# Attention pipeline deepened by one stage: value weighting and output projection moved a step later on all five engines, with PSUM banks reassigned

A Trainium2 kernel in raw Bass, reviewed for correctness before it was run.

## The reference

~~~python
import numpy as np
import jax
import jax.numpy as jnp
def _softmax(x, axis=-1):
    return jax.nn.softmax(x, axis=axis)
def _gelu(x):
    return jax.nn.gelu(x, approximate=True)
def _silu(x):
    return jax.nn.silu(x)
def _sigmoid(x):
    return jax.nn.sigmoid(x)
def _layernorm(x, axis=-1, eps=1e-05):
    m = jnp.mean(x, axis=axis, keepdims=True)
    v = jnp.var(x, axis=axis, keepdims=True)
    return (x - m) / jnp.sqrt(v + eps)
def _scatter_add(tgt, idx, src, axis=0):
    return tgt.at[idx].add(src)
def _segment_sum(src, seg, n):
    return jax.ops.segment_sum(src, seg, n)
kernel_name = 'mk_seq_postln_d1_jaxref_r4_1978d0'
def setup_inputs(seed: int=0):
    np.random.seed(seed)
    _w = jnp.asarray
    def _L0_attn_setup():
        import jax, jax.numpy as jnp
        import numpy as np
        import math
        B, S, DM, H = (4, 1024, 256, 16)
        HD = DM // H
        key = jax.random.key(seed)
        ks = jax.random.split(key, 5)
        def xavier(k, shape):
            bound = math.sqrt(6.0 / (shape[0] + shape[1]))
            return jax.random.uniform(k, shape, jnp.float32, -bound, bound)
        return {'x': jax.random.normal(ks[0], (B, S, DM), jnp.float32), 'Wq': xavier(ks[1], (DM, DM)), 'Wk': xavier(ks[2], (DM, DM)), 'Wv': xavier(ks[3], (DM, DM)), 'Wfc': xavier(ks[4], (DM, DM))}
    _L0_attn_in = _L0_attn_setup()
    def _L0_ffn_setup():
        import jax, jax.numpy as jnp
        import numpy as np
        from jax import lax
        B, S, H = (2, 256, 256)
        I = 128
        E = 32
        TOP_K = 4
        N_GROUP = 4
        TOPK_GROUP = 2
        SCALE = 2.5
        N_SHARED = 2
        SH_I = I * N_SHARED
        def _route(tokens, router_weight, router_bias):
            logits = tokens.astype(jnp.float32) @ router_weight.astype(jnp.float32).T
            scores = jax.nn.sigmoid(logits)
            sfc = scores + router_bias[None, :]
            T = tokens.shape[0]
            grp = sfc.reshape(T, N_GROUP, E // N_GROUP)
            group_scores = lax.top_k(grp, 2)[0].sum(-1)
            _, gidx = lax.top_k(group_scores, TOPK_GROUP)
            gmask = jax.nn.one_hot(gidx, N_GROUP, dtype=sfc.dtype).sum(1)
            smask = jnp.broadcast_to(gmask[:, :, None], (T, N_GROUP, E // N_GROUP)).reshape(T, E)
            tmp = jnp.where(smask > 0, sfc, 0.0)
            _, topk_idx = lax.top_k(tmp, TOP_K)
            topk_w = jnp.take_along_axis(scores, topk_idx, axis=1)
            topk_w = topk_w / (topk_w.sum(-1, keepdims=True) + 1e-20)
            topk_w = topk_w * SCALE
            return (topk_idx, topk_w)
        key = jax.random.key(seed)
        ks = jax.random.split(key, 10)
        std = 0.02
        return {'hidden_states': jax.random.normal(ks[0], (B, S, H), jnp.float32), 'router_weight': jax.random.normal(ks[1], (E, H), jnp.float32) * std, 'router_bias': jnp.zeros((E,), jnp.float32), 'gate_w': jax.random.normal(ks[2], (E, I, H), jnp.float32) * std, 'up_w': jax.random.normal(ks[3], (E, I, H), jnp.float32) * std, 'down_w': jax.random.normal(ks[4], (E, H, I), jnp.float32) * std, 'shared_gate_w': jax.random.normal(ks[5], (SH_I, H), jnp.float32) * std, 'shared_up_w': jax.random.normal(ks[6], (SH_I, H), jnp.float32) * std, 'shared_down_w': jax.random.normal(ks[7], (H, SH_I), jnp.float32) * std}
    _L0_ffn_in = _L0_ffn_setup()
    _d = {'L0_attn_x': _L0_attn_in['x'], 'L0_attn_Wq': _L0_attn_in['Wq'], 'L0_attn_Wk': _L0_attn_in['Wk'], 'L0_attn_Wv': _L0_attn_in['Wv'], 'L0_attn_Wfc': _L0_attn_in['Wfc'], 'L0_ffn_router_weight': _L0_ffn_in['router_weight'], 'L0_ffn_router_bias': _L0_ffn_in['router_bias'], 'L0_ffn_gate_w': _L0_ffn_in['gate_w'], 'L0_ffn_up_w': _L0_ffn_in['up_w'], 'L0_ffn_down_w': _L0_ffn_in['down_w'], 'L0_ffn_shared_gate_w': _L0_ffn_in['shared_gate_w'], 'L0_ffn_shared_up_w': _L0_ffn_in['shared_up_w'], 'L0_ffn_shared_down_w': _L0_ffn_in['shared_down_w']}
    _x0 = _d['L0_attn_x']
    _d['L0_attn_x'] = jax.random.normal(jax.random.fold_in(jax.random.key(seed), 1), (4, 1024, 256), dtype=_x0.dtype)
    del _x0
    return _d
def reference(L0_attn_x, L0_attn_Wq, L0_attn_Wk, L0_attn_Wv, L0_attn_Wfc, L0_ffn_router_weight, L0_ffn_router_bias, L0_ffn_gate_w, L0_ffn_up_w, L0_ffn_down_w, L0_ffn_shared_gate_w, L0_ffn_shared_up_w, L0_ffn_shared_down_w):
    def _L0_attn_ref(x, Wq, Wk, Wv, Wfc):
        import jax, jax.numpy as jnp
        import numpy as np
        import math
        B, S, DM, H = (4, 1024, 256, 16)
        HD = DM // H
        b, s, dm = x.shape
        h, hd = (H, dm // H)
        Q = (x @ Wq.T).reshape(b, s, h, hd)
        K = (x @ Wk.T).reshape(b, s, h, hd)
        V = (x @ Wv.T).reshape(b, s, h, hd)
        scores = jnp.einsum('bshd,bstd->bsht', Q, K) / math.sqrt(hd)
        attn = jax.nn.softmax(scores, axis=-1)
        out = jnp.einsum('bsht,bstd->bshd', attn, V).reshape(b, s, dm)
        return out @ Wfc.T
    def _L0_ffn_ref(hidden_states, router_weight, router_bias, gate_w, up_w, down_w, shared_gate_w, shared_up_w, shared_down_w):
        import jax, jax.numpy as jnp
        import numpy as np
        from jax import lax
        B, S, H = (2, 256, 256)
        I = 128
        E = 32
        TOP_K = 4
        N_GROUP = 4
        TOPK_GROUP = 2
        SCALE = 2.5
        N_SHARED = 2
        SH_I = I * N_SHARED
        def _route(tokens, router_weight, router_bias):
            logits = tokens.astype(jnp.float32) @ router_weight.astype(jnp.float32).T
            scores = jax.nn.sigmoid(logits)
            sfc = scores + router_bias[None, :]
            T = tokens.shape[0]
            grp = sfc.reshape(T, N_GROUP, E // N_GROUP)
            group_scores = lax.top_k(grp, 2)[0].sum(-1)
            _, gidx = lax.top_k(group_scores, TOPK_GROUP)
            gmask = jax.nn.one_hot(gidx, N_GROUP, dtype=sfc.dtype).sum(1)
            smask = jnp.broadcast_to(gmask[:, :, None], (T, N_GROUP, E // N_GROUP)).reshape(T, E)
            tmp = jnp.where(smask > 0, sfc, 0.0)
            _, topk_idx = lax.top_k(tmp, TOP_K)
            topk_w = jnp.take_along_axis(scores, topk_idx, axis=1)
            topk_w = topk_w / (topk_w.sum(-1, keepdims=True) + 1e-20)
            topk_w = topk_w * SCALE
            return (topk_idx, topk_w)
        tokens = hidden_states.reshape(-1, H)
        topk_idx, topk_w = _route(tokens, router_weight, router_bias)
        gate_vals = jax.nn.silu(jnp.einsum('th,eih->tei', tokens, gate_w))
        up_vals = jnp.einsum('th,eih->tei', tokens, up_w)
        hidden_vals = gate_vals * up_vals
        expert_out = jnp.einsum('tei,ehi->teh', hidden_vals, down_w)
        sel = jnp.take_along_axis(expert_out, topk_idx[:, :, None], axis=1)
        mixed = (sel * topk_w[:, :, None].astype(sel.dtype)).sum(1)
        mixed = mixed.reshape(hidden_states.shape)
        sg = jax.nn.silu(jnp.einsum('bsh,ih->bsi', hidden_states, shared_gate_w))
        su = jnp.einsum('bsh,ih->bsi', hidden_states, shared_up_w)
        shared = jnp.einsum('bsi,hi->bsh', sg * su, shared_down_w)
        return mixed + shared
    x = L0_attn_x
    x = _layernorm(x + _L0_attn_ref(x, L0_attn_Wq, L0_attn_Wk, L0_attn_Wv, L0_attn_Wfc), axis=-1)
    x = _layernorm(x + _L0_ffn_ref(x, L0_ffn_router_weight, L0_ffn_router_bias, L0_ffn_gate_w, L0_ffn_up_w, L0_ffn_down_w, L0_ffn_shared_gate_w, L0_ffn_shared_up_w, L0_ffn_shared_down_w), axis=-1)
    return x
_drawn_inputs = setup_inputs
def setup_inputs(seed=0):
    import zlib
    import numpy as np
    out = dict(_drawn_inputs(seed))
    spreads = {'L0_ffn_router_bias': (0.0, 0.51)}
    factors = {'L0_ffn_router_weight': 4.564,
     'L0_ffn_gate_w': 3.824,
     'L0_ffn_up_w': 3.778,
     'L0_ffn_down_w': 3.778,
     'L0_ffn_shared_gate_w': 3.405,
     'L0_ffn_shared_up_w': 3.363,
     'L0_ffn_shared_down_w': 3.368}
    for name, (base, spread) in spreads.items():
        noise = np.random.default_rng([zlib.crc32(name.encode()), seed]).standard_normal(out[name].shape)
        drawn = base * np.exp(spread * noise) if base else spread * noise
        out[name] = jnp.asarray(drawn.astype(out[name].dtype))
    for name, factor in factors.items():
        out[name] = (out[name] * factor).astype(out[name].dtype)
    return out
~~~

## The kernel before

This version passed the check below.

Parts that the change does not touch are left out, as marked.

~~~python
from contextlib import ExitStack
import concourse.bass as bass
from concourse import mybir
F32 = mybir.dt.float32
BF16 = mybir.dt.bfloat16
U32 = mybir.dt.uint32
I32 = mybir.dt.int32
ALU = mybir.AluOpType
ACT = mybir.ActivationFunctionType
AX = mybir.AxisListType.X
P = 128
NTOK, DM = 4096, 256
NT = NTOK // P
KC = DM // P
NH = 16
HD = DM // NH
NE, EI = 32, 128
TOPK, NGROUP = 4, 4
GSZ = NE // NGROUP
SHI = 256
SCALE = 2.5
EPS = 1e-5
CT = 512
CH = NTOK // CT
TPC = CT // P
SLOT = 8
GRP = CT // SLOT
QB, KB = 2, 4
HALF = 2
SUP = GRP // 4 // HALF
ROW = DM + 8
ID, WT = DM, DM + 1
FILL_ACT, FILL_SP = 10, 20
QUAD = 4
MAXTILES = NTOK * TOPK // P + NE - 1
EBITS = 5
assert NE == 1 << EBITS
SLOTS = 2 * P
PADS = SLOTS + SLOTS // QUAD
REGION = NTOK + P
XROWS = NE * REGION + QUAD * P
NOWHERE = 1 << 18
assert MAXTILES + QUAD <= SLOTS
class Tile:
    def __init__(self, pair, par, ways=2):
        self.pair, self.par, self.ways, self.n = pair, par, ways, pair * ways + par
    def ago(self, k):
# ... lines 48 to 54 left out
def each_step(eng, first, last, lead, lag, body, ways=2, unroll=2):
# ... lines 56 to 63 left out
    for s in range(hi, last + 1):
        body(Tile(s // ways, s % ways, ways))
def chunk(n):
    return 0 <= n < CH
def build(nc, xT, x, wqkv, wfc, wr, rbias, wsgu, wsd, wgu, wd, out):
    xs = nc.dram_tensor("expert_rows", [XROWS, ROW], F32).ap()
    z = nc.dram_tensor("pick_rows", [TOPK * NTOK, DM], F32).ap()
    q_slots = nc.dram_tensor("q_slots", [CH, SLOT, DM, GRP], F32).ap()
    k_slots = nc.dram_tensor("k_slots", [CH, SLOT, DM, GRP], F32).ap()
    v_slots = nc.dram_tensor("v_slots", [CH, SLOT, DM, GRP], F32).ap()
    o_slots = nc.dram_tensor("o_slots", [CH, SLOT, DM, GRP], F32).ap()
    with ExitStack() as ctx:
        def sb(name, shape, dt=F32):
            return ctx.enter_context(nc.sbuf_tensor(name, shape, dt))
        def bank(name):
            return ctx.enter_context(nc.psum_tensor(name, [P, 512], F32))
        def sem(name):
            return ctx.enter_context(nc.semaphore(name))
# ... lines 82 to 118 left out
        PT = over(wgu_sb, 14336, HALF, 512)
        O_sb = over(wgu_sb, 15360, HD * GRP)
        xT_sb = [over(wd_sb, i * 1024, KC, CT) for i in range(2)]
        QT = over(wd_sb, 2048, KC, CT)
        KT = over(wd_sb, 3072, KC, CT)
        VT = over(wd_sb, 4096, KC, CT)
        OT = [over(wd_sb, 5120 + i * 1024, KC, CT) for i in range(2)]
        WD_EARLY, GU_EARLY = 5120 // DM, 6144 // (KC * 2 * EI)
# ... lines 127 to 192 left out
        DWAYS = 4
# ... lines 194 to 198 left out
        SEMS = """xT_loaded0 xT_loaded1 x_loaded0 x_loaded1 qkv_w small_w big_w consts pads cast zeros bits masks
# ... lines 200 to 209 left out
        S = {name: sem(name) for name in SEMS}
# ... lines 211 to 217 left out
        NSMALL = 5 * 16
        NCONST = 13
        NBIG = 5
        QUADS = PADS + NE
# ... lines 222 to 237 left out
        def _(sp):
            def load_xT(n):
                if n >= 2:
                    sp.wait_ge(S["proj_ready"], 6 * (n - 1))
                sp.dma_start(xT_sb[n % 2][:, :, :], xT[n * P:(n + 1) * P, :].rearrange("p (k t) -> p k t", k=KC))\
                    .then_inc(xT_loaded[n % 2], 16)
            def load_x(n):
                if n >= 2:
                    sp.wait_ge(S["res_ready"], 2 * (n - 1))
                sp.dma_start(x_sb[n % 2][:, :, :],
                             x[n * CT:(n + 1) * CT, :].rearrange("(k p) c -> p k c", p=P))\
                    .then_inc(x_loaded[n % 2], 16)
            def write_slots(dram, tensor, n, done, landed):
                sp.wait_ge(S["evac"], 6 * n + done)
                for hh in range(KC):
                    sp.dma_start(slot_rows(dram, n)[hh * P:(hh + 1) * P],
# ... lines 254 to 263 left out
            def read_k(n):
                sp.wait_ge(S["k_wr"], 32 * (n + 1))
                rows = k_slots[n].rearrange("t (d h) g -> (t d) (h g)", d=HD)
                for t in range(SLOT):
                    sp.dma_start(K2[t * HD:(t + 1) * HD, (t % KB) * 1024:(t % KB + 1) * 1024],
                                 rows[t * HD:(t + 1) * HD, :]).then_inc(S["k_rd"], 16)
            def read_v(n):
                sp.wait_ge(S["v_wr"], 32 * (n + 1))
                if n:
                    sp.wait_ge(S["o_ready"], 2 * n)
                rows = v_slots[n].rearrange("t (j d) g -> (t j) (d g)", d=HD)
                for c in range(KB):
                    sp.dma_start(V2[c * 32:(c + 1) * 32, c * 1024:(c + 1) * 1024],
                                 rows[c * 32:(c + 1) * 32, :]).then_inc(S["v_rd"], 16)
            def write_o(n):
                sp.wait_ge(S["o_copied"], 2 * (n + 1))
                sp.dma_start(o_slots[n].rearrange("t (h d) g -> (t h) (d g)", d=HD), O_sb).then_inc(S["o_wr"], 16)
            def read_o(n):
                sp.wait_ge(S["o_wr"], 16 * (n + 1))
                if n >= 2:
                    sp.wait_ge(S["y_ready"], 2 * (n - 1))
                for hh in range(KC):
                    sp.dma_start(OT[n % 2][:, hh, :].rearrange("p (t g) -> p t g", t=SLOT),
                                 slot_rows(o_slots, n)[hh * P:(hh + 1) * P]).then_inc(S["o_rd"], 16)
            load_xT(0)
            sp.dma_start(wqkv_sb[:, :, :], wqkv).then_inc(S["qkv_w"], 16)
            for s in range(CH + 1):
                a, p = s, s - 1
                if chunk(a + 1):
                    load_xT(a + 1)
                if s == 0:
                    for dst, src in ((wfc_sb[:, :, :], wfc), (wr_sb[:, :, :], wr), (wsgu_sb[:, :, :], wsgu),
                                     (wsd_sb[:, :, :], wsd), (bias_sb[:, :], rbias)):
                        sp.dma_start(dst, src).then_inc(S["small_w"], 16)
                    sp.wait_ge(S["zeros"], 3)
                if chunk(p):
                    load_x(p)
                if chunk(a):
                    write_slots(q_slots, QT, a, 2, S["q_wr"])
                    write_slots(k_slots, KT, a, 4, S["k_wr"])
                    write_slots(v_slots, VT, a, 6, S["v_wr"])
                    read_q(a)
                    read_k(a)
                else:
                    sp.wait_ge(S["v_wr"], 32 * CH)
                    sp.wait_ge(S["proj_ready"], 6 * CH)
                    sp.dma_start(wd_sb[:, 0:WD_EARLY * DM], wd[:, 0:WD_EARLY * DM]).then_inc(S["big_w"], 16)
                    sp.wait_ge(S["s_ready"], 2 * CH)
                    width = GU_EARLY * KC * 2 * EI
                    sp.dma_start(wgu_sb[:, 0:width], wgu[:, 0:width]).then_inc(S["big_w"], 16)
                if chunk(p):
                    write_o(p)
                if chunk(a):
                    read_v(a)
                if chunk(p):
                    read_o(p)
            sp.wait_ge(S["o_ready"], 2 * CH)
            sp.wait_ge(S["o_rd"], 32 * CH)
            half = (GU_EARLY + 10) * KC * 2 * EI
            sp.dma_start(wgu_sb[:, width:half], wgu[:, width:half]).then_inc(S["big_w"], 16)
            sp.dma_start(wgu_sb[:, half:], wgu[:, half:]).then_inc(S["big_w"], 16)
            sp.wait_ge(S["y_ready"], 2 * CH)
            sp.dma_start(wd_sb[:, WD_EARLY * DM:NE * DM], wd[:, WD_EARLY * DM:NE * DM])\
                .then_inc(S["big_w"], 16)
            quads = n_quads(sp)
            fill_padding(sp, FILL_ACT, FILL_SP, S["filled_sp"])
            for i in range(TPC):
                sp.wait_ge(scattered[i], 16 * TOPK * CH)
            sp.wait_ge(S["filled_act"], 16 * FILL_ACT)
            sp.wait_ge(S["filled_sp"], 16 * (FILL_SP - FILL_ACT))
            sp.wait_ge(S["filled_pool"], 16 * (NE - FILL_SP))
            sp.wait_ge(S["pads"], 16 * QUAD)
            def load_rows(pair, par, first):
                if not first:
                    sp.wait_ge(S["cX_ps"], 2 * pair + par - 1)
                    sp.wait_ge(S["cmeta"], 2 * pair + par - 1)
                for j in range(2):
                    row = sp.value_load(tab[0:1, bass.ds(pair * QUAD + 2 * par + j, 1)],
                                        min_val=0, max_val=XROWS - P)
                    sp.dma_start(xt[par][:, j, :], xs[bass.ds(row, P), :]).then_inc(xt_loaded[par], 16)
# ... lines 344 to 358 left out
        def _(pool):
# ... lines 360 to 398 left out
            def scatter_rows(e):
                pool.wait_ge(S["pos_ready"], e + 1)
                for i in range(TPC):
                    pool.wait_ge(S["staged"], TPC * e + i + 1)
                    for k in range(TOPK):
                        pool.indirect_dma_start(
                            xs, bass.IndirectOffsetOnAxis(ap=pos[:, i, k:k + 1], axis=0),
                            stage[:, i, k, :], None, bounds_check=XROWS - 1,
                            oob_is_err=False).then_inc(scattered[i], 16)
            for s in range(CH + 3):
                p, b, e = s - 1, s - 2, s - 3
                if chunk(p):
                    for hf in range(HALF):
                        expand(p, hf)
                if chunk(b):
                    invert(b)
                if chunk(e):
                    scatter_rows(e)
            quads = n_quads(pool)
            fill_padding(pool, FILL_SP, NE, S["filled_pool"])
            def scatter_y(pair, par):
                wait_apart(pool, S["ids_ready"], pair * 2 + par + 1)
                wait_apart(pool, S["cy_copied"], pair * 2 + par + 1)
                for j in range(2):
                    pool.indirect_dma_start(
# ... lines 424 to 443 left out
        def _(act):
# ... lines 445 to 448 left out
            def exponents(p):
                for hf in range(HALF):
                    act.wait_ge(S["qk_shift"], 2 * p + hf + 1)
                    act.activation(expd[:, hf, :], soft[:, hf, :], ACT.Exp, scale=HD ** -0.5)\
                        .then_inc(S["exp_ready"], 1)
# ... lines 454 to 462 left out
            def evacuate(a):
                for j, (dst, landed) in enumerate(((QT, "q_wr"), (QT, "q_wr"), (KT, "k_wr"), (KT, "k_wr"))):
                    act.wait_ge(S["proj_ready"], 6 * a + j + 1)
                    if a and j % 2 == 0:
                        act.wait_ge(S[landed], 32 * a)
                    act.activation(dst[:, j % 2, :], banks[j % 2][:, :], ACT.Copy).then_inc(S["evac"], 1)
                for j in range(2):
                    act.wait_ge(S["proj_ready"], 6 * a + j + 5)
                    if a and j == 0:
                        act.wait_ge(S["v_wr"], 32 * a)
                    to = VT[:, j, :].rearrange("p (c t g q) -> p t g c q", c=4, t=2, q=4)
                    for half in range(2):
                        for tb in range(2):
                            at = (2 * half + tb) * P
                            q = 2 * tb + half
                            last = act.activation(to[:, :, :, :, q],
                                                  banks[j][:, at:at + P].rearrange("p (t g c) -> p t g c", t=2, c=4),
                                                  ACT.Copy)
                    last.then_inc(S["evac"], 1)
            def copy_o(p):
                for hf in range(HALF):
                    act.wait_ge(S["o_ready"], 2 * p + hf + 1)
                    if p and hf == 0:
                        act.wait_ge(S["o_wr"], 16 * p)
                    act.activation(O_sb.rearrange("p (d g) -> p g d", d=HD)[:, hf * 32:(hf + 1) * 32, :],
                                   banks[4 + hf][:, :].rearrange("p (g d) -> p g d", d=HD), ACT.Copy)\
                        .then_inc(S["o_copied"], 1)
            def shared_inputs(b):
                for k in range(KC):
# ... lines 492 to 495 left out
                act.wait_ge(S["logits_ready"], b + 1)
                if b:
                    act.wait_ge(S["onehot_ready"], b)
                act.activation(eneg[:, :], banks[6][:, 0:TPC * NE], ACT.Exp, scale=-1.0).then_inc(S["eneg_ready"], 1)
                for f in range(2):
                    act.wait_ge(S["gu_ready"], 2 * b + f + 1)
                    if b:
                        act.wait_ge(S["hs_ready"], 2 * b - 1 + f)
                    act.activation(th[:, f, :], banks[2 * f][:, :], ACT.Tanh, scale=0.5).then_inc(S["th_ready"], 1)
            for s in range(CH + 3):
                a, p, b, e = s, s - 1, s - 2, s - 3
                if chunk(a):
                    evacuate(a)
                if chunk(p):
                    exponents(p)
                if chunk(e):
                    stage_rows(e)
                if chunk(p):
                    copy_o(p)
                if chunk(b):
                    shared_inputs(b)
            act.wait_ge(S["tab_ready"], 1)
            fill_padding(act, 0, FILL_ACT, S["filled_act"])
            quads = n_quads(act)
            def copy_xT(n, par):
                act.wait_ge(S["cX_ps"], n + 1)
                if not (isinstance(n, int) and n < 2):
                    act.wait_ge(S["cgu_ps"], n - 1)
                act.activation(xtT[par][:, :], banks[2][:, :], ACT.Copy).then_inc(S["cX_copied"], 1)
# ... lines 525 to 530 left out
            def pairs(quad, par, has_prev, has_next):
# ... lines 532 to 538 left out
                if has_prev:
                    first = isinstance(n, int) and n < 3
                    copy_y(n - 1, 1 - par, None if first else (quad * 32 if par else quad * 32 - 32))
            copy_xT(0, 0)
            quads_with_ends(act, quads, pairs)
# ... lines 544 to 550 left out
                act.wait_ge(stored[par], 16 * (NT // DWAYS))
        @block.tensor
        def _(pe):
            pe.wait_ge(S["consts"], NCONST)
            pe.wait_ge(S["qkv_w"], 16)
            def mm(dst, lhsT, rhs, k, n):
                return pe.matmul(dst, lhsT, rhs, start=(k == 0), stop=(k == n - 1))
            def out_project(b):
                pe.wait_ge(S["o_rd"], 32 * (b + 1))
                for i in range(TPC):
                    for k in range(KC):
                        last = mm(banks[4 + i // 2][:, (i % 2) * DM:(i % 2 + 1) * DM],
                                  OT[b % 2][:, k, i * P:(i + 1) * P], wfc_sb[:, k, :], k, KC)
                    if i % 2:
                        last.then_inc(S["y_ready"], 1)
            q_cols = Q2.rearrange("p (m g) -> p m g", g=GRP)
            k_cols = K2.rearrange("p (m g) -> p m g", g=GRP)
            v_cols = V2.rearrange("p (m g) -> p m g", g=GRP)
            def score(p):
                pe.wait_ge(S["q_rd"], 32 * (p + 1))
                pe.wait_ge(S["k_rd"], 128 * (p + 1))
                if p >= 2:
                    pe.wait_ge(S["hs_ready"], 2 * (p - 1))
                for hf in range(HALF):
                    for i in range(SUP):
                        for c in range(4):
                            g = (hf * SUP + i) * 4 + c
                            last = mm(banks[2 + hf][32 * c:32 * (c + 1), i * 64:(i + 1) * 64],
                                      q_cols[:, :, g], k_cols[:, :, g], 0, 1)
                    last.then_inc(S["s_ready"], 1)
            def shared_down(e):
                pe.wait_ge(S["hs_ready"], 2 * (e + 1))
                if e:
                    pe.wait_ge(S["sx_ready"], 2 * e)
                pe.wait_ge(S["eneg_ready"], e + 1)
                for i in range(TPC):
                    for k in range(2):
                        last = mm(banks[7 - i // 2][:, (i % 2) * DM:(i % 2 + 1) * DM],
                                  hsT[:, k, i * P:(i + 1) * P], wsd_sb[:, k, :], k, 2)
                    if i % 2:
                        last.then_inc(S["sd_ready"], 1)
            def count_picks(e):
                pe.wait_ge(S["onehot_ready"], e + 1)
                pe.wait_ge(S["evac"], 6 * min(e + 4, CH))
                if e:
                    pe.wait_ge(S["rk"], RK * e - (RK - 1))
                ranks = banks[0][:, 0:(TPC + 1) * NE].rearrange("p (i e) -> p i e", e=NE)
                pe.matmul(ranks, ident[:, :],
                          ranks_sb[:, TPC, :].unsqueeze(1).broadcast_to([P, TPC + 1, NE]), start=True, stop=False)
                for i in range(TPC):
                    for k in range(TOPK):
                        pe.matmul(ranks[:, i, :], before_b[:, :], onehot[:, i, k, :], start=False, stop=False)
                for i in range(TPC):
                    n = TPC - i
                    for k in range(TOPK):
                        last = pe.matmul(ranks[:, i + 1:, :], ones_b[:, :],
                                         onehot[:, i, k, :].unsqueeze(1).broadcast_to([P, n, NE]),
                                         start=False, stop=(i == TPC - 1 and k == TOPK - 1))
                last.then_inc(S["rank_ready"], 1)
            def project(a):
                pe.wait_ge(xT_loaded[a % 2], 16 * (a // 2 + 1))
                if a >= 3:
                    pe.wait_ge(S["hs_ready"], 2 * (a - 3) + 1)
                for j in range(6):
                    if 6 * a + j >= 2:
                        pe.wait_ge(S["evac"], 6 * a + j - 1)
                    for k in range(KC):
                        last = mm(banks[j % 2][:, :], wqkv_sb[:, k, j * P:(j + 1) * P], xT_sb[a % 2][:, k, :], k, KC)
                    last.then_inc(S["proj_ready"], 1)
            def weigh(p):
                pe.wait_ge(S["v_rd"], 64 * (p + 1))
                b = p - 1
                for hf in range(HALF):
                    pe.wait_ge(S["ptx_ready"], 4 * p + 2 * (hf + 1))
                    if chunk(b):
                        pe.wait_ge(S["res_ready"], 2 * b + hf + 1)
                    for i in range(SUP):
                        for tb in range(2):
                            for half in range(2):
                                q = 2 * half + tb
                                at = 4 * i + 2 * tb + half
                                last = mm(banks[4 + hf][32 * q:32 * (q + 1), i * 64:(i + 1) * 64],
                                          PTx[:, hf, at, :],
                                          v_cols[:, :, hf * 32 + at], 0, 1)
                    last.then_inc(S["o_ready"], 1)
            def turn(b):
                pe.wait_ge(S["x1_ready"], TPC * (b + 1))
                if chunk(b + 1):
                    pe.wait_ge(S["qk_shift"], 2 * (b + 2))
                if b:
                    pe.wait_ge(S["hs_ready"], 2 * b)
                for k in range(KC):
                    for i in range(TPC):
                        last = pe.transpose(banks[2 + k][:, i * P:(i + 1) * P], x1[b % 2][:, i, k * P:(k + 1) * P],
                                            ident[:, :])
                    last.then_inc(S["x1T_ps"], 1)
            def gates(b):
                pe.wait_ge(S["x1T_copied"], KC * (b + 1))
                if b:
                    pe.wait_ge(S["sx_ready"], 2 * b)
                for i in range(TPC):
                    for k in range(KC):
                        last = mm(banks[6][:, i * NE:(i + 1) * NE], x1T_sb[:, k, i * P:(i + 1) * P], wr_sb[:, k, :],
                                  k, KC)
                last.then_inc(S["logits_ready"], 1)
                pe.wait_ge(S["evac"], 6 * min(b + 3, CH))
                if b:
                    pe.wait_ge(S["rk"], RK * b - (RK - 1))
                for f in range(2):
                    for u in range(2):
                        at = u * SHI + f * P
                        for k in range(KC):
                            last = mm(banks[2 * f + u][:, :], wsgu_sb[:, k, at:at + P], x1T_sb[:, k, :], k, KC)
                    last.then_inc(S["gu_ready"], 1)
            for s in range(CH + 3):
                a, p, b, e = s, s - 1, s - 2, s - 3
                if s == 1:
                    pe.wait_ge(S["small_w"], NSMALL)
                if chunk(a):
                    project(a)
                if chunk(p):
                    score(p)
                if chunk(b):
                    out_project(b)
                if chunk(e):
                    shared_down(e)
                    count_picks(e)
                if chunk(p):
                    weigh(p)
                if chunk(b):
                    turn(b)
                    gates(b)
            pe.wait_ge(S["b"], BSTEPS)
            for c in range(4):
                last = pe.transpose(tr_ps[0:1, c * P:(c + 1) * P], slot_row[:, c:c + 1], ident[:, :])
            last.then_inc(S["tabT"], 1)
            pe.wait_ge(S["big_w"], 16 * NBIG)
            quads = n_quads(pe)
            def transposes(n, par, quad):
                pe.wait_ge(xt_loaded[par], quad * 32 + 32)
                if not (isinstance(n, int) and n < 1):
                    pe.wait_ge(S["cX_copied"], n)
                for j in range(2):
# ... lines 694 to 701 left out
            def pairs(quad, par, has_prev, has_next):
                n = quad * 2 + par
                if has_next:
                    transposes(n + 1, 1 - par, quad if par == 0 else quad + 1)
                if par == 0:
                    word[0] = quad_experts(quad)
                for j in range(2):
                    woff = expert(word[0], 2 * par + j) * (KC * 2 * EI)
                    if j == 0:
                        pe.wait_ge(S["cX_copied"], n + 1)
                        if not (isinstance(n, int) and n < 2):
                            pe.wait_ge(S["ch_ready"], 2 * n - 2)
                    for k in range(KC):
                        c = (j * KC + k) * P
                        last = mm(banks[par][:, j * 2 * EI:(j + 1) * 2 * EI], xtT[par][:, c:c + P],
                                  wgu_sb[:, bass.ds(woff + k * 2 * EI, 2 * EI)], k, KC)
                    if j == 0 and has_prev:
                        transpose_h(n - 1)
                last.then_inc(S["cgu_ps"], 1)
# ... lines 721 to 730 left out
            def down(n, par, slot):
                pe.wait_ge(S["chT_copied"], n + 1)
                if not (isinstance(n, int) and n < 2):
                    pe.wait_ge(S["cy_copied"], n - 1)
                for j in range(2):
                    last = mm(banks[6 + par][:, j * DM:(j + 1) * DM], chT[:, j * P:(j + 1) * P],
                              wd_sb[:, bass.ds(expert(word[0], slot + j) * DM, DM)], 0, 1)
                last.then_inc(S["cy_ps"], 1)
# ... lines 739 to 742 left out
            def sum_rows(t):
# ... lines 744 to 746 left out
                for i in range(2):
                    mm(banks[t.par][:, 0:DM], ident[:, :], z2[t.par][:, i, :], i, 3)
                mm(banks[t.par][:, 0:DM], ident[:, :], sx[:, bass.ds(t.n * DM, DM)], 2, 3)\
                    .then_inc(S["d_ps"], 1)
            each_step(pe, 0, NT - 1, 0, 0, sum_rows, DWAYS, 1)
        @block.vector
        def _(dve):
# ... lines 754 to 762 left out
            dve.wait_ge(S["masks"], 3)
            dve.tensor_scalar(t2_mask[:, 0:1], t2_mask[:, 1:2], -1.0, 1.0, ALU.mult, ALU.add).then_inc(S["masks"], 1)
            dve.wait_ge(S["masks"], 4)
            dve.wait_ge(S["consts"], NCONST)
            dve.wait_ge(S["small_w"], NSMALL)
            dve.wait_ge(S["cast"], 2)
            def residual(b):
                dve.wait_ge(x_loaded[b % 2], 16 * (b // 2 + 1))
                for pair in range(2):
                    dve.wait_ge(S["y_ready"], 2 * b + pair + 1)
                    dve.tensor_tensor(res[:, 2 * pair:2 * pair + 2, :], x_sb[b % 2][:, 2 * pair:2 * pair + 2, :],
                                      banks[4 + pair][:, :].rearrange("p (i c) -> p i c", c=DM), ALU.add)\
                        .then_inc(S["res_ready"], 1)
                for i in range(TPC):
                    if i % 2 == 0:
                        dve.wait_ge(S["res_ready"], 2 * b + i // 2 + 1)
                    dve.bn_stats(stats[:, i, :], res[:, i, :]).then_inc(S["st"], 1)
                for i in range(TPC):
                    dve.wait_ge(S["st"], TPC * b + i + 1)
                    dve.bn_aggr(mvt[:, i, :], stats[:, i, :]).then_inc(S["mvs"], 1)
                dve.wait_ge(S["mvs"], TPC * (b + 1))
                dve.tensor_scalar(vepst[:, :], mvt[:, :, 1], EPS, None, ALU.add).then_inc(S["veps_ready"], 1)
            def normalise(b):
                dve.wait_ge(S["rstd_ready"], b + 1)
# ... lines 787 to 797 left out
            def shift(p, hf):
# ... lines 799 to 801 left out
                dve.tensor_tensor(parts(soft, hf), score_view(hf), spread(smax, hf), ALU.subtract)\
                    .then_inc(S["qk_shift"], 1)
            def weights(p, hf):
                dve.wait_ge(S["exp_ready"], 2 * p + hf + 1)
                dve.tensor_reduce(psum_row[:, hf, :], parts(expd, hf), AX, ALU.add).then_inc(S["p_sum"], 1)
                dve.wait_ge(S["p_sum"], 2 * p + hf + 1)
                dve.reciprocal(prec[:, hf, :], psum_row[:, hf, :]).then_inc(S["p_rec"], 1)
# ... lines 809 to 815 left out
            def add_shared(e):
                for pair in range(2):
                    dve.wait_ge(S["sd_ready"], 2 * e + pair + 1)
                    at = (TPC * e + 2 * pair) * DM
                    dve.tensor_tensor(sx[:, at:at + 2 * DM].rearrange("p (i c) -> p i c", c=DM),
                                      x1[e % 2][:, 2 * pair:2 * pair + 2, :],
                                      banks[7 - pair][:, :].rearrange("p (i c) -> p i c", c=DM), ALU.add)\
                        .then_inc(S["sx_ready"], 1)
            def place(e):
                dve.wait_ge(S["rank_ready"], e + 1)
                dve.tensor_copy(ranks_sb[:, :, :],
                                banks[0][:, 0:(TPC + 1) * NE].rearrange("p (i e) -> p i e", e=NE))\
                    .then_inc(S["rk"], 1)
                dve.wait_ge(S["rk"], RK * e + 1)
                dve.tensor_tensor(wsel[:, :, :, :], onehot[:, :, :, :],
                                  ranks_sb[:, 0:TPC, :].unsqueeze(2).broadcast_to([P, TPC, TOPK, NE]), ALU.mult)\
                    .then_inc(S["rk"], 1)
                dve.wait_ge(S["rk"], RK * e + 2)
                dve.tensor_reduce(rank[:, :, :], wsel[:, :, :, :], AX, ALU.add).then_inc(S["rk"], 1)
                dve.wait_ge(S["rk"], RK * e + 3)
                for i in range(TPC):
                    if e:
                        dve.wait_ge(scattered[i], 16 * TOPK * e)
                dve.scalar_tensor_tensor(out=pos[:, :, :], in0=bidx[:, :, 0:TOPK], scalar=float(REGION),
                                         in1=rank[:, :, :], op0=ALU.mult, op1=ALU.add).then_inc(S["pos_ready"], 1)
            def gated(b, f):
                dve.wait_ge(S["th_ready"], 2 * b + f + 1)
                dve.scalar_tensor_tensor(out=th[:, f, :], in0=th[:, f, :], scalar=1.0, in1=banks[2 * f][:, :],
                                         op0=ALU.add, op1=ALU.mult).then_inc(S["gth_ready"], 1)
                dve.wait_ge(S["gth_ready"], 2 * b + f + 1)
                if b and f == 0:
                    dve.wait_ge(S["sd_ready"], 2 * b)
                dve.scalar_tensor_tensor(out=hsT[:, f, :], in0=th[:, f, :], scalar=0.5, in1=banks[2 * f + 1][:, :],
                                         op0=ALU.mult, op1=ALU.mult).then_inc(S["hs_ready"], 1)
            def route(b):
                done = [0]
# ... lines 852 to 856 left out
                dve.wait_ge(S["eneg_ready"], b + 1)
                at(dve.tensor_scalar(eneg1[:, :], eneg[:, :], 1.0, None, ALU.add))
                after()
                at(dve.reciprocal(sig[:, :, :].rearrange("p t e -> p (t e)"), eneg1[:, :]))
                after()
                at(dve.tensor_tensor(sfc[:, :].rearrange("p (t e) -> p t e", e=NE), sig[:, :, :],
                                     bias_sb[:, :].unsqueeze(1).broadcast_to([P, TPC, NE]), ALU.add))
                after()
                for g in range(TPC * NGROUP):
# ... lines 866 to 879 left out
                at(dve.tensor_tensor(beats[:, :, :, :].rearrange("p t g h -> p (t g h)"),
                                     beats[:, :, :, :].rearrange("p t g h -> p (t g h)"),
                                     ties[:, :, :, :].rearrange("p t g h -> p (t g h)"), ALU.add))
                after()
                at(dve.tensor_reduce(grank[:, :], beats[:, :, :, :].rearrange("p t g h -> p (t g) h"), AX, ALU.add))
                gated(b, 0)
                after()
# ... lines 887 to 905 left out
                after()
                at(dve.tensor_reduce(w4[:, :, :], wsel[:, :, :, :], AX, ALU.add))
                after()
                at(dve.tensor_reduce(wsum[:, :], w4[:, :, :], AX, ALU.add))
                after()
                at(dve.tensor_scalar(wsum1[:, :], wsum[:, :], 1e-20, None, ALU.add))
                after()
                at(dve.reciprocal(wrec[:, :], wsum1[:, :]))
                after()
                if b:
                    dve.wait_ge(S["staged"], TPC * b)
                dve.scalar_tensor_tensor(out=idw[:, :, :, 1], in0=w4[:, :, :], scalar=SCALE / 2,
                                         in1=wrec[:, :].unsqueeze(2).broadcast_to([P, TPC, TOPK]),
                                         op0=ALU.mult, op1=ALU.mult).then_inc(S["idw_ready"], 1)
                dve.tensor_scalar(idw[:, :, :, 0], outid[:, :, :], float(b * CT), None, ALU.add)\
                    .then_inc(S["idw_ready"], 1)
                assert done[0] == ROUTE
            for s in range(CH + 3):
                p, b, e = s - 1, s - 2, s - 3
                if chunk(p):
                    for hf in range(HALF):
                        shift(p, hf)
                        weights(p, hf)
                if chunk(b):
                    residual(b)
                if chunk(e):
                    add_shared(e)
                    place(e)
                if chunk(b):
                    normalise(b)
                    route(b)
# ... lines 937 to 940 left out
            def after():
                dve.wait_ge(S["b"], steps[0])
            dve.wait_ge(S["rk"], RK * (CH - 1) + 1)
            at(dve.tensor_scalar(cnt_u[:, :], ranks_sb[:, TPC, :], float(P - 1), None, ALU.add))
            after()
            at(dve.tensor_scalar(ntile_u[:, :], cnt_u[:, :], 7, None, ALU.logical_shift_right))
            after()
            at(dve.tensor_copy(ntile[:, :], ntile_u[:, :]))
            after()
            at(dve.tensor_tensor_scan(tend[:, :], ones_e[:, :], ntile[:, :], 0.0, ALU.mult, ALU.add))
            after()
            for c in range(2):
                at(dve.tensor_scalar(past[:, c, :], tend[:, :], slot_col[:, c:c + 1], None, ALU.is_le))
            after()
            at(dve.tensor_reduce(slot_e[:, :], past[:, :, :], AX, ALU.add))
            at(dve.tensor_tensor(pend[:, :, :], past[:, :, :],
                                 tend[:, :].unsqueeze(1).broadcast_to([P, 2, NE]), ALU.mult))
# ... lines 958 to 1023 left out
            def dstep(t):
                a, b = t.ago(1), t.ago(2)
                if t.exists:
                    dve.wait_ge(z_loaded[t.par], t.pair * 16 + 16)
                    if t.since(DWAYS):
                        dve.wait_ge(S["d_ps"], t.n - (DWAYS - 1))
                    dve.tensor_tensor(z2[t.par][:, :, :], zt[t.par][:, 0:2, :], zt[t.par][:, 2:4, :], ALU.add)\
                        .then_inc(S["d_a"], 1)
                if b.exists:
                    dve.wait_ge(S["drstd_ready"], b.n + 1)
                    if b.since(DWAYS):
                        dve.wait_ge(stored[b.par], b.pair * 16)
                    dve.tensor_scalar(o2[b.par][:, :], banks[b.par][:, 0:DM], mv[b.par][:, 0:1],
                                      rstd[b.par][:, 0:1], ALU.subtract, ALU.mult)\
# ... lines 1038 to 1047 left out
ROUTE = 39
RK = 3
BSTEPS = 13
def kernel(L0_attn_x, L0_attn_Wq, L0_attn_Wk, L0_attn_Wv, L0_attn_Wfc, L0_ffn_router_weight,
# ... lines 1052 to 1080 left out
    for name, a in ins.items():
        a = np.ascontiguousarray(a)
        arrays[f"in_{name}"] = a
        args.append(nc.dram_tensor(f"in_{name}", a.shape, mybir.dt.from_np(a.dtype), kind="ExternalInput").ap())
    args.append(nc.dram_tensor("out_0", (NTOK, DM), F32, kind="ExternalOutput").ap())
# ... lines 1086 to 1089 left out
~~~

## The change

The change splits the attention work of a chunk over one more pipeline step. Scores and softmax of chunk s-1 now overlap with the value product of chunk s-2, and the output projection and routing fall back to chunk s-3. The tensor engine's value product then no longer waits in the same step for the softmax it has just fed. To make room, the output projection moves to banks 0 and 1, the pick counts move to bank 4, and the waits guarding each bank are rewritten for the new order.

~~~diff
--- before.py
+++ after.py
@@ -286,38 +286,38 @@
                     sp.dma_start(OT[n % 2][:, hh, :].rearrange("p (t g) -> p t g", t=SLOT),
                                  slot_rows(o_slots, n)[hh * P:(hh + 1) * P]).then_inc(S["o_rd"], 16)
             load_xT(0)
             sp.dma_start(wqkv_sb[:, :, :], wqkv).then_inc(S["qkv_w"], 16)
-            for s in range(CH + 1):
-                a, p = s, s - 1
+            for s in range(CH + 2):
+                a, p, q = s, s - 1, s - 2
                 if chunk(a + 1):
                     load_xT(a + 1)
                 if s == 0:
                     for dst, src in ((wfc_sb[:, :, :], wfc), (wr_sb[:, :, :], wr), (wsgu_sb[:, :, :], wsgu),
                                      (wsd_sb[:, :, :], wsd), (bias_sb[:, :], rbias)):
                         sp.dma_start(dst, src).then_inc(S["small_w"], 16)
                     sp.wait_ge(S["zeros"], 3)
-                if chunk(p):
-                    load_x(p)
+                if chunk(q):
+                    load_x(q)
                 if chunk(a):
                     write_slots(q_slots, QT, a, 2, S["q_wr"])
                     write_slots(k_slots, KT, a, 4, S["k_wr"])
                     write_slots(v_slots, VT, a, 6, S["v_wr"])
                     read_q(a)
                     read_k(a)
-                else:
+                elif s == CH:
                     sp.wait_ge(S["v_wr"], 32 * CH)
                     sp.wait_ge(S["proj_ready"], 6 * CH)
                     sp.dma_start(wd_sb[:, 0:WD_EARLY * DM], wd[:, 0:WD_EARLY * DM]).then_inc(S["big_w"], 16)
                     sp.wait_ge(S["s_ready"], 2 * CH)
                     width = GU_EARLY * KC * 2 * EI
                     sp.dma_start(wgu_sb[:, 0:width], wgu[:, 0:width]).then_inc(S["big_w"], 16)
+                if chunk(q):
+                    write_o(q)
                 if chunk(p):
-                    write_o(p)
-                if chunk(a):
-                    read_v(a)
-                if chunk(p):
-                    read_o(p)
+                    read_v(p)
+                if chunk(q):
+                    read_o(q)
             sp.wait_ge(S["o_ready"], 2 * CH)
             sp.wait_ge(S["o_rd"], 32 * CH)
             half = (GU_EARLY + 10) * KC * 2 * EI
             sp.dma_start(wgu_sb[:, width:half], wgu[:, width:half]).then_inc(S["big_w"], 16)
@@ -404,10 +404,10 @@
                         pool.indirect_dma_start(
                             xs, bass.IndirectOffsetOnAxis(ap=pos[:, i, k:k + 1], axis=0),
                             stage[:, i, k, :], None, bounds_check=XROWS - 1,
                             oob_is_err=False).then_inc(scattered[i], 16)
-            for s in range(CH + 3):
-                p, b, e = s - 1, s - 2, s - 3
+            for s in range(CH + 4):
+                p, b, e = s - 1, s - 3, s - 4
                 if chunk(p):
                     for hf in range(HALF):
                         expand(p, hf)
                 if chunk(b):
@@ -501,18 +501,18 @@
                     act.wait_ge(S["gu_ready"], 2 * b + f + 1)
                     if b:
                         act.wait_ge(S["hs_ready"], 2 * b - 1 + f)
                     act.activation(th[:, f, :], banks[2 * f][:, :], ACT.Tanh, scale=0.5).then_inc(S["th_ready"], 1)
-            for s in range(CH + 3):
-                a, p, b, e = s, s - 1, s - 2, s - 3
+            for s in range(CH + 4):
+                a, p, q, b, e = s, s - 1, s - 2, s - 3, s - 4
                 if chunk(a):
                     evacuate(a)
                 if chunk(p):
                     exponents(p)
+                if chunk(q):
+                    copy_o(q)
                 if chunk(e):
                     stage_rows(e)
-                if chunk(p):
-                    copy_o(p)
                 if chunk(b):
                     shared_inputs(b)
             act.wait_ge(S["tab_ready"], 1)
             fill_padding(act, 0, FILL_ACT, S["filled_act"])
@@ -556,11 +556,12 @@
             def mm(dst, lhsT, rhs, k, n):
                 return pe.matmul(dst, lhsT, rhs, start=(k == 0), stop=(k == n - 1))
             def out_project(b):
                 pe.wait_ge(S["o_rd"], 32 * (b + 1))
+                pe.wait_ge(S["evac"], 6 * min(b + 4, CH))
                 for i in range(TPC):
                     for k in range(KC):
-                        last = mm(banks[4 + i // 2][:, (i % 2) * DM:(i % 2 + 1) * DM],
+                        last = mm(banks[i // 2][:, (i % 2) * DM:(i % 2 + 1) * DM],
                                   OT[b % 2][:, k, i * P:(i + 1) * P], wfc_sb[:, k, :], k, KC)
                     if i % 2:
                         last.then_inc(S["y_ready"], 1)
             q_cols = Q2.rearrange("p (m g) -> p m g", g=GRP)
@@ -568,10 +569,12 @@
             v_cols = V2.rearrange("p (m g) -> p m g", g=GRP)
             def score(p):
                 pe.wait_ge(S["q_rd"], 32 * (p + 1))
                 pe.wait_ge(S["k_rd"], 128 * (p + 1))
-                if p >= 2:
-                    pe.wait_ge(S["hs_ready"], 2 * (p - 1))
+                if p >= 1:
+                    pe.wait_ge(S["qk_shift"], 2 * p)
+                if p >= 3:
+                    pe.wait_ge(S["hs_ready"], 2 * (p - 2))
                 for hf in range(HALF):
                     for i in range(SUP):
                         for c in range(4):
                             g = (hf * SUP + i) * 4 + c
@@ -590,12 +593,12 @@
                     if i % 2:
                         last.then_inc(S["sd_ready"], 1)
             def count_picks(e):
                 pe.wait_ge(S["onehot_ready"], e + 1)
-                pe.wait_ge(S["evac"], 6 * min(e + 4, CH))
+                pe.wait_ge(S["o_copied"], 2 * min(e + 2, CH - 1) + 1)
                 if e:
                     pe.wait_ge(S["rk"], RK * e - (RK - 1))
-                ranks = banks[0][:, 0:(TPC + 1) * NE].rearrange("p (i e) -> p i e", e=NE)
+                ranks = banks[4][:, 0:(TPC + 1) * NE].rearrange("p (i e) -> p i e", e=NE)
                 pe.matmul(ranks, ident[:, :],
                           ranks_sb[:, TPC, :].unsqueeze(1).broadcast_to([P, TPC + 1, NE]), start=True, stop=False)
                 for i in range(TPC):
                     for k in range(TOPK):
@@ -608,23 +611,25 @@
                                          start=False, stop=(i == TPC - 1 and k == TOPK - 1))
                 last.then_inc(S["rank_ready"], 1)
             def project(a):
                 pe.wait_ge(xT_loaded[a % 2], 16 * (a // 2 + 1))
-                if a >= 3:
-                    pe.wait_ge(S["hs_ready"], 2 * (a - 3) + 1)
+                if a >= 4:
+                    pe.wait_ge(S["hs_ready"], 2 * (a - 4) + 1)
                 for j in range(6):
                     if 6 * a + j >= 2:
                         pe.wait_ge(S["evac"], 6 * a + j - 1)
                     for k in range(KC):
                         last = mm(banks[j % 2][:, :], wqkv_sb[:, k, j * P:(j + 1) * P], xT_sb[a % 2][:, k, :], k, KC)
                     last.then_inc(S["proj_ready"], 1)
             def weigh(p):
                 pe.wait_ge(S["v_rd"], 64 * (p + 1))
-                b = p - 1
+                e = p - 3
                 for hf in range(HALF):
                     pe.wait_ge(S["ptx_ready"], 4 * p + 2 * (hf + 1))
-                    if chunk(b):
-                        pe.wait_ge(S["res_ready"], 2 * b + hf + 1)
+                    if p:
+                        pe.wait_ge(S["o_copied"], 2 * p - 1 + hf)
+                    if chunk(e) and hf == 0:
+                        pe.wait_ge(S["rk"], RK * e + 1)
                     for i in range(SUP):
                         for tb in range(2):
                             for half in range(2):
                                 q = 2 * half + tb
@@ -634,10 +639,9 @@
                                           v_cols[:, :, hf * 32 + at], 0, 1)
                     last.then_inc(S["o_ready"], 1)
             def turn(b):
                 pe.wait_ge(S["x1_ready"], TPC * (b + 1))
-                if chunk(b + 1):
-                    pe.wait_ge(S["qk_shift"], 2 * (b + 2))
+                pe.wait_ge(S["qk_shift"], 2 * min(b + 3, CH))
                 if b:
                     pe.wait_ge(S["hs_ready"], 2 * b)
                 for k in range(KC):
                     for i in range(TPC):
@@ -652,32 +656,30 @@
                     for k in range(KC):
                         last = mm(banks[6][:, i * NE:(i + 1) * NE], x1T_sb[:, k, i * P:(i + 1) * P], wr_sb[:, k, :],
                                   k, KC)
                 last.then_inc(S["logits_ready"], 1)
-                pe.wait_ge(S["evac"], 6 * min(b + 3, CH))
-                if b:
-                    pe.wait_ge(S["rk"], RK * b - (RK - 1))
+                pe.wait_ge(S["res_ready"], 2 * (b + 1))
                 for f in range(2):
                     for u in range(2):
                         at = u * SHI + f * P
                         for k in range(KC):
                             last = mm(banks[2 * f + u][:, :], wsgu_sb[:, k, at:at + P], x1T_sb[:, k, :], k, KC)
                     last.then_inc(S["gu_ready"], 1)
-            for s in range(CH + 3):
-                a, p, b, e = s, s - 1, s - 2, s - 3
+            for s in range(CH + 4):
+                a, p, q, b, e = s, s - 1, s - 2, s - 3, s - 4
                 if s == 1:
                     pe.wait_ge(S["small_w"], NSMALL)
                 if chunk(a):
                     project(a)
                 if chunk(p):
                     score(p)
+                if chunk(q):
+                    weigh(q)
                 if chunk(b):
                     out_project(b)
                 if chunk(e):
                     shared_down(e)
                     count_picks(e)
-                if chunk(p):
-                    weigh(p)
                 if chunk(b):
                     turn(b)
                     gates(b)
             pe.wait_ge(S["b"], BSTEPS)
@@ -770,9 +772,9 @@
                 dve.wait_ge(x_loaded[b % 2], 16 * (b // 2 + 1))
                 for pair in range(2):
                     dve.wait_ge(S["y_ready"], 2 * b + pair + 1)
                     dve.tensor_tensor(res[:, 2 * pair:2 * pair + 2, :], x_sb[b % 2][:, 2 * pair:2 * pair + 2, :],
-                                      banks[4 + pair][:, :].rearrange("p (i c) -> p i c", c=DM), ALU.add)\
+                                      banks[pair][:, :].rearrange("p (i c) -> p i c", c=DM), ALU.add)\
                         .then_inc(S["res_ready"], 1)
                 for i in range(TPC):
                     if i % 2 == 0:
                         dve.wait_ge(S["res_ready"], 2 * b + i // 2 + 1)
@@ -823,9 +825,9 @@
                         .then_inc(S["sx_ready"], 1)
             def place(e):
                 dve.wait_ge(S["rank_ready"], e + 1)
                 dve.tensor_copy(ranks_sb[:, :, :],
-                                banks[0][:, 0:(TPC + 1) * NE].rearrange("p (i e) -> p i e", e=NE))\
+                                banks[4][:, 0:(TPC + 1) * NE].rearrange("p (i e) -> p i e", e=NE))\
                     .then_inc(S["rk"], 1)
                 dve.wait_ge(S["rk"], RK * e + 1)
                 dve.tensor_tensor(wsel[:, :, :, :], onehot[:, :, :, :],
                                   ranks_sb[:, 0:TPC, :].unsqueeze(2).broadcast_to([P, TPC, TOPK, NE]), ALU.mult)\
@@ -919,10 +921,10 @@
                                          op0=ALU.mult, op1=ALU.mult).then_inc(S["idw_ready"], 1)
                 dve.tensor_scalar(idw[:, :, :, 0], outid[:, :, :], float(b * CT), None, ALU.add)\
                     .then_inc(S["idw_ready"], 1)
                 assert done[0] == ROUTE
-            for s in range(CH + 3):
-                p, b, e = s - 1, s - 2, s - 3
+            for s in range(CH + 4):
+                p, b, e = s - 1, s - 3, s - 4
                 if chunk(p):
                     for hf in range(HALF):
                         shift(p, hf)
                         weights(p, hf)
~~~

## The check

The check is the build for the chip, then a run in the instruction-level simulator with its race detector on. The run must end, and the outputs must be finite and agree with the reference within bounds. The ways it can end:

A. it passes
B. a data race: two accesses to the same memory (SBUF, PSUM or DRAM) that nothing orders, a PSUM bank conflict among them
C. a semaphore race: a wait that different increments can meet, or an increment or clear that is not ordered with a wait and can change what the wait sees
D. deadlock or hang: instructions wait on each other for ever, whether the build finds the cycle, the simulator stops, or the run times out
E. NaN or inf turns up in an output or on the way
F. wrong values: finite, but they differ from the reference by more than the check allows
G. a read of memory that was never written or still holds another tile's data, or an access out of bounds
H. the build refuses the kernel: no space, an operand or instruction that the hardware rules do not allow, or a check of the builder such as low-precision accumulation
I. the chip stops the program with an error

## The review, before the run

Below, s is the step and CH = 8. PE now runs project(s), score(s-1), weigh(s-2), out_project(s-3), shared_down/count_picks(s-4), turn/gates(s-3).

**Checked and found ordered**
- Banks 2/3: score(p) waits `qk_shift` 2p and `hs_ready` 2(p-2), which cover shift(p-1) and gates(p-3). turn(b) waits `2 * min(b + 3, CH)`, which covers score(b+2).
- Bank 4: weigh(q) waits `o_copied` 2q-1+hf, and `rk` RK*(q-3)+1 for the pick counts of the step before. count_picks(e) waits `2 * min(e + 2, CH - 1) + 1`, the first half of copy_o(e+2).
- Banks 6/7: the `sx_ready` and `eneg_ready` waits keep their relative distance.
- Early weight loads: at s == 8 the `s_ready` 16 wait still covers the last score. `width` is still defined, and step 9 handles write_o(7) and read_o(7).
- V2: read_v(p) waits `o_ready` 2p, which PE step s supplies.
- x_sb: load_x(n) waits for residual(n-2), and its semaphores are split by parity.
- Deadlock: every wait in step s leads to the same step earlier in an engine's order, or to an earlier step. No cycle was found.
- Shapes, dtypes and accumulation groups are unchanged by the bank moves.

**`o_rd`, the least trusted place**

out_project(b) waits `S["o_rd"], 32 * (b + 1)`. read_o(n) issues two DMAs of 16 each on that one semaphore. Its own waits are `o_wr` 16(n+1) and `y_ready` 2(n-1), the latter being out_project(n-2).

In the old order, out_project(s-2) stood before weigh(s-1) on PE. read_o(b+1) follows weigh(b+1), through copy_o and write_o, so it could not be issued until out_project(b) had passed its wait.

Now weigh(b+1) stands before out_project(b). Take step 3:
- PE runs weigh(1), then waits `o_rd` >= 32 for out_project(0).
- ACT copies chunk 1, and SP runs write_o(1) and read_o(1). read_o(1) has no `y_ready` wait because n < 2.
- No engine need have waited on `o_rd` for read_o(0) before read_o(1) is issued.

Unless SP's wait on `o_wr` for write_o(1) covers read_o(0), four DMAs can therefore be outstanding on `o_rd`, and 32 can be reached with increments from chunk 1 instead of chunk 0. For larger b, `y_ready` 2b names only out_project(b-1), so the question stays.

The Trainium skill's DMA page warns that two DMAs in flight on one semaphore can fill each other's count, and says that queue order does not order completion. `xT_loaded` and `x_loaded` are split by parity for this reason; `o_rd` is not.

**Banks 0/1 at the tail**

out_project(b) waits only `o_rd` and `evac`. gates(b-1) f=0 used banks 0 and 1 one step earlier, and ACT's Tanh and DVE's `gated(b-1, 0)` read them. Through step 7, project(s) covers this with `hs_ready` 2(a-4)+1. At step 8, score(7) covers it with `hs_ready` 10.

At step 9 neither runs. weigh(7) waits `v_rd`, `ptx_ready`, `o_copied` 13 and 14, and `rk` 13. None of these follows gated(5, 0), which sits deep in route(5) after place(4). out_project(6) may overwrite bank 0 before that read, and step 10 repeats it with chunk 7. The `hs_ready` wait in shared_down(e) comes too late, after out_project. This is a PSUM data race, though six steps after the `o_rd` question.

**Not visible**

expand(p) writes PTx, and score(p) now precedes weigh(p-1), so `s_ready` no longer implies that PTx is free. An explicit `o_ready` wait must exist in lines that are left out. If it is missing, a data race would come earlier still.

The main doubt is whether the detector treats same-queue DMA increments as ordered. If it does, the bank 0/1 race is what remains.

A 4, B 37, C 51, D 3, E 1, F 3, G 1, H 0, I 0.

Forecast: C

## The result

The version failed with a data race.

~~~text
PsumBankConflict: PSUM bank conflict (core 0): PE WRITE(bank0) and the earlier Activation READ(bank0) both use PSUM bank 0, partitions 0-31, and nothing orders them: the earlier instruction is Activation instruction #199 and engine PE is only synchronized with Activation instructions through #197. Two engines may not access one 2048-byte PSUM bank within the same 32-partition quadrant at the same time, reads included and whether or not their bytes overlap (here partitions 0-127 on Activation and 0-127 on PE): the bank is one single-ported RAM per partition and the hardware does not arbitrate. On trn2 the NEFF runs to completion and NRT reports TRAINIUM_NC_ERROR_TYPE_PSUM_COLLISION (NRT_EXEC_COMPLETED_WITH_ERR, code 1004), a colliding read can return corrupted data and a colliding Activation or DVE write is mostly dropped; measured for every pairing of a PE write, an Activation read or write and a DVE read or write in one block, clean across quadrants and across banks. Order the two with a semaphore wait, or put them on different banks. (neuron-cc's scheduler fences such pairs, in a pass concourse does not run; Tile serializes the accesses to each PSUM bank.)
Prior Instruction I-1640 : ACT Activation wait:S[hs_ready]>=9 out=[dt.float32@th_set:[[1024, 128], [1, 512]]] in=[dt.float32@bank0_set:[[512, 128], [1, 512]], 0, 0.5, 0] func=ActivationFunctionType.Tanh  update:S[th_ready]++1
Current Instruction I-3625 :  PE Matmult wait:S[evac]>=48 out=[dt.float32@bank0_set:[[512, 128], [1, 256]]] in=[dt.float32@wfc_sb_set:[[512, 128], [1, 256]], dt.float32@wd_sb_set+5120:[[8192, 128], [1, 128]]] start_tensor_calc=True stop_tensor_calc=False tile_size=(128, 128) tile_position=(0, 0) 
~~~

## The repair

A later version passed the same check. Against the failing version:

~~~diff
--- before.py
+++ after.py
@@ -552,18 +552,20 @@
         @block.tensor
         def _(pe):
             pe.wait_ge(S["consts"], NCONST)
             pe.wait_ge(S["qkv_w"], 16)
             def mm(dst, lhsT, rhs, k, n):
                 return pe.matmul(dst, lhsT, rhs, start=(k == 0), stop=(k == n - 1))
             def out_project(b):
                 pe.wait_ge(S["o_rd"], 32 * (b + 1))
                 pe.wait_ge(S["evac"], 6 * min(b + 4, CH))
+                if b:
+                    pe.wait_ge(S["hs_ready"], 2 * b - 1)
                 for i in range(TPC):
                     for k in range(KC):
                         last = mm(banks[i // 2][:, (i % 2) * DM:(i % 2 + 1) * DM],
                                   OT[b % 2][:, k, i * P:(i + 1) * P], wfc_sb[:, k, :], k, KC)
                     if i % 2:
                         last.then_inc(S["y_ready"], 1)
             q_cols = Q2.rearrange("p (m g) -> p m g", g=GRP)
             k_cols = K2.rearrange("p (m g) -> p m g", g=GRP)
             v_cols = V2.rearrange("p (m g) -> p m g", g=GRP)
~~~

## Why

**The fault.** The change moves the output projection from banks 4/5 to banks 0/1:

`last = mm(banks[i // 2][:, (i % 2) * DM:(i % 2 + 1) * DM],`

Banks 0 and 1 also hold the f = 0 half of the shared gate and up products, which `gates` writes through `banks[2 * f + u]`. ACT's Tanh reads bank 0, then DVE's `gated` reads banks 0 and 1. The new `out_project(b)` waits only for `o_rd` and `evac`. From b = 5 on, where `evac` stays at 48, neither follows the DVE reads of what `gates(b-1)` wrote one step earlier. Nor does either follow the Tanh there.

**Which trip.**
- The Activation waits `hs_ready` >= 9. In `shared_inputs` that value is `2 * b - 1 + f`, and bank 0 means f = 0, so this is Tanh for chunk 5.
- The PE instruction has `wfc_sb` as one operand and `wd_sb_set+5120` as the other. The latter is `OT[0]`, so the chunk is even. `evac` >= 48 means b >= 4. The chunk whose projection follows `gates(5)` is 6, so it is `out_project(6)`, in step 9.

**Why only at the tail.** In step s, `out_project(s-3)` needs `hs_ready` at 2(s-4)+1.
- Up to step 7, `project(s)` waits `2 * (a - 4) + 1`, exactly that number.
- In step 8, `project` no longer runs, but `score(7)` waits `2 * (p - 2)` = 10, and 9 is needed.
- In step 9, `score` has ended too, and 11 is needed. The highest `hs_ready` PE has waited for is 10, in `score(7)`, `shared_down(4)` and `turn(5)`. `weigh(7)` waits `o_copied` 13 and 14, both signalled by `copy_o(6)`, which ACT runs before `shared_inputs(5)`. `rk` 13 comes from `place(4)`, which DVE runs before `route(5)`. `evac` 48 comes from step 7.

The latest ACT work that PE has waited for is the x1T copies of chunk 5, through `x1T_copied` in `gates(5)`. After them come the `eneg` activation and then Tanh. That fits "through #197" against "#199".

`shared_down(5)` does wait for `hs_ready` 12, but it stands after `out_project(6)`. In step 10, `out_project(7)` has the same gap: 13 needed, 12 waited for. The message does not mention it.

**The repair.** `pe.wait_ge(S["hs_ready"], 2 * b - 1)` gives 11 for b = 6 and 13 for b = 7. That increment is on the `hsT` instruction of `gated(b-1, 0)`, the last reader of bank 1. It runs after that chunk's read of bank 0 in `gated`, which in turn waits for `th_ready` from the Tanh. One wait therefore covers ACT and DVE on both banks. It is a true ordering, not a way round the checker. `if b:` is right, since chunk 0 has no earlier gates. Up to step 8 the wait repeats what is already known. Nothing else changed between the two versions.

**Not settled.** The message names one conflict, and the DVE reads of banks 0 and 1 were not reported, although by the code they were equally open. The sharing of `o_rd` by two chunks is unchanged in the repaired version, which passed. This check does not object to it, but the printed text does not show why.

## On a chip

The code leaves the order open, so harm on a chip is possible. By the tool message and the Trainium skill's PSUM page, a PE write and an ACT read of one bank and quadrant at once raise a collision (status 1004), and the read can return wrong data. By the code, a PE write that simply came before the Tanh would replace chunk 5's gate values. Whether the timing at the tail would bring this about was not run.

## The review in hindsight

The review found the actual fault and placed it exactly: "At step 9 neither runs", "out_project(6) may overwrite bank 0 before that read", with Tanh among the readers and the waits of `weigh(7)` listed and ruled out. It still forecast C, at 51 against 37 for B.

What misled the choice was "four DMAs can therefore be outstanding on `o_rd`". The review assumed that the check would object to two chunks' increments on one semaphore, and it noted this as its "main doubt" without settling it. The run went through `out_project(0)` to `out_project(5)` without such a complaint, and the repaired version passed with `o_rd` untouched.

The printed code could not decide how the detector treats those DMAs. It did fully establish the bank conflict: 11 needed, 10 waited for, and no rule of the detector in doubt. That finding deserved the higher weight.

The concern about PTx rested on lines that are left out, and the repaired version passed without any change there.

## What to carry to other kernels

When a PSUM bank gets a new user, list the last reader of every older user and find the wait that orders the two. If that wait belongs to another function in the same step, check the drain steps of the pipeline, where that function no longer runs. Here `project` and `score` carried the ordering up to step 8 and it was gone in step 9. Put the wait in the function that writes the bank, so that it does not end with another function's trips, and check its count on the first and last trips.
